# A change to a kernel

A Trainium2 kernel in Tile. Each change is traced through the code before it is run; then its result is given, and at the end why.

## The inputs

From the reference program:

~~~python
kernel_name = 'mk_gnn_preln_d1_gnn_r8_4bba0d'
~~~

The reference program's inputs, by name, type and shape:

~~~text
x: float32 [12500, 128]
src: int32 [400000]
dst: int32 [400000]
edge_attr_20: float32 [400000, 20]
edge_weight: float32 [400000]
L0_gnn_W_in2f: float32 [128, 128]
L0_gnn_W_f1: float32 [128, 20]
L0_gnn_b_f1: float32 [128]
L0_gnn_W_f2: float32 [128, 128]
L0_gnn_b_f2: float32 [128]
L0_gnn_W_o1: float32 [128, 128]
L0_gnn_b_o1: float32 [128]
L0_gnn_W_o2: float32 [128, 128]
L0_gnn_b_o2: float32 [128]
~~~

## The kernel

This version passes the check below. Parts that the changes do not touch are left out, as marked.

~~~python
import math
from contextlib import ExitStack
import concourse.bass as bass
import concourse.tile as tile
from concourse import mybir
from concourse._compat import with_exitstack
from concourse.masks import make_identity
F32 = mybir.dt.float32
BF = mybir.dt.bfloat16
I32 = mybir.dt.int32
F16 = mybir.dt.float16
U8 = mybir.dt.uint8
AF = mybir.ActivationFunctionType
ALU = mybir.AluOpType
AX = mybir.AxisListType
ET = mybir.EngineType
PSUM = bass.MemoryType.PSUM
P = 128
EPS = 1e-5
ALPHA, MU = 0.01, 2.5
ZS = MU * (1.0 - ALPHA) * math.sqrt(2.0)
GC = (1.0 - ALPHA) / ZS
LIN = ALPHA / GC
# ... lines 24 to 35 stand in the diff
SIGMA = 4.95
ROW = P + 1
BIG = 2047.0
ZP = 128
ROUND = 12582912.0
NOBIN_ROW = float(1 << 17)
@with_exitstack
def gnn_kernel(
    ctx: ExitStack,
    tc: tile.TileContext,
    x: bass.AP,
    src_row: bass.AP,
    src_col: bass.AP,
# ... lines 49 to 61 left out
):
    nc = tc.nc
    N, D = x.shape
    R, E = f_t.shape
    NT = E // P
    assert D == P and E % P == 0
    NB = (N + P - 1) // P
# ... lines 69 to 73 left out
    sups = chunks(NT, SUP)
    NS = len(sups)
    PER = SUP // GRP
    NG = (NT + GRP - 1) // GRP
    eps_of, left = [], NS
    for n in PARTS:
        n = min(n, left)
        if n:
            eps_of.append((NS - left, n))
            left -= n
    if left:
        eps_of[-1] = (eps_of[-1][0], eps_of[-1][1] + left)
    EPOCHS = len(eps_of)
    CAP, ZMIN = [], []
    for a, n in eps_of:
        last_groups = UNPAIRED / (SUP // GRP)
# ... lines 90 to 96 stand in the diff
        ZMIN.append(max(0, math.floor((n * SUP * P * P / N - dev) / ZP) * ZP) if len(ZMIN) < BUFS else 0)
    assert all(c <= CAP[k % BUFS] for k, c in enumerate(CAP)) and (EPOCHS - 1) // BUFS < GRP
    Q = [c // P for c in CAP]
    ROWS = 2 * max(Q)
    SPAN = [ROWS // q for q in Q]
    assert all(NB * c + P + max(CAP) + 2 * int(BIG) < NOBIN_ROW and c < BIG - 1 for c in CAP)
    const = ctx.enter_context(tc.tile_pool(name="const", bufs=1))
    dram = ctx.enter_context(tc.tile_pool(name="dram", bufs=1, space=bass.MemoryType.DRAM))
    HEAD = 4
    h_dram = dram.tile([N + P, 3 * D], BF, name="h_dram")
    h_head = dram.tile([HEAD * P, 3 * D], BF, name="h_head")
    rel_dram = dram.tile([1, E], U8, name="rel_dram")
    SPILL = P + int(BIG) + max(CAP)
    SPILLS = 2
    stores = [dram.tile([NB * CAP[k] + SPILLS * SPILL, ROW], F32, name=f"buf{k}") for k in range(min(BUFS, EPOCHS))]
    bufs = [stores[k % BUFS][0:NB * CAP[k], :] for k in range(EPOCHS)]
    wide = [stores[k % BUFS][0:NB * CAP[k] + SPILLS * SPILL, :] for k in range(EPOCHS)]
    tab = dram.tile([N + P, D], F32, name="tab")
    NEWS = 20
    BATCH = 6
    STACK = 6 * R
    w_parts = dram.tile([2 * (STACK + 3), P], BF, name="w_parts")
    f_parts = dram.tile([STACK * (NS - NEWS), SUP * P], BF, name="f_parts")
    ident = const.tile([P, P], F32, name="ident")
    eps = const.tile([P, 1], F32, name="eps")
    nc.vector.memset(eps, EPS)
    pcol = const.tile([P, 1], F32, name="pcol")
    nc.gpsimd.iota(pcol, pattern=[[0, 1]], base=0, channel_multiplier=1,
                   allow_small_or_imprecise_dtypes=True)
    prow = const.tile([P, 1], F32, name="prow")
# ... lines 127 to 141 left out
    ones_h = const.tile([P, P], F16, name="ones_h")
    rest_h = const.tile([P, P], F16, name="rest_h")
    assert NB % 2 == 0
    twos_h = const.tile([P, P], F16, name="twos_h")
    def early_constants():
        nc.vector.memset(onesb, 1.0)
        nc.vector.memset(ones_h, 1.0)
        nc.vector.tensor_copy(rest_h[:, :NB], irow[:, :NB])
        nc.vector.tensor_scalar(lift, ident, BIG, None, op0=ALU.mult)
        nc.vector.scalar_tensor_tensor(tri, irow, pcol, lift, op0=ALU.is_gt, op1=ALU.add)
# ... lines 152 to 158 left out
    EARLY = eps_of[-SENT_LAST][0]
    kept_tile = EARLY * SUP
    ix_kept = const.tile([P, NT - kept_tile], I32, name="ix_kept")
    kept_rows = dram.tile([P, NT - kept_tile, ROW], F32, name="kept_rows")
    assert NB <= 256
# ... lines 164 to 178 left out
    w1s = const.tile([P, P], BF, name="w1s")
    wls = const.tile([P, P], BF, name="wls")
# ... lines 181 to 183 left out
    drow = const.tile([P, SPILLS * EPOCHS], F32, name="drow")
    CB = 2
    zero = const.tile([ZP, CB * max(c - z for c, z in zip(CAP[:BUFS], ZMIN)) * ROW // ZP], F32, name="zero")
    cleans = [(b, n) for b, n in chunks(NB - 1, CB)] + [(NB - 1, 1)]
    def clear(k, c, engine):
        b, n = cleans[c]
        if b == NB - 1:
            m = CAP[k] * ROW // ZP
            rows = bufs[k][b * CAP[k]:(b + 1) * CAP[k], :].rearrange("(p s) r -> p (s r)", p=ZP)
# ... lines 193 to 195 left out
        m = (CAP[k] - ZMIN[k]) * ROW // ZP
        rows = bufs[k][b * CAP[k]:(b + n) * CAP[k], :].rearrange("(b c) r -> b c r", c=CAP[k])[:, ZMIN[k]:, :]
# ... lines 198 to 201 left out
    mv = const.tile([P, NB, 2], F32, name="mv")
    rstd = const.tile([P, NB], F32, name="rstd")
    down = const.tile([P, NB], F32, name="down")
    def stats(pool, b):
        st = pool.tile([P, 6], F32, name="st")
        nc.vector.bn_stats(st, x_sb[:, b, :])
        nc.vector.bn_aggr(mv[:, b, :], st)
    def deviations(a, b):
        nc.scalar.activation(rstd[:, a:b], mv[:, a:b, 1], AF.Sqrt, bias=eps)
        scaled_means(a, b)
    def scaled_means(a, b):
        nc.vector.reciprocal(rstd[:, a:b], rstd[:, a:b])
        nc.vector.scalar_tensor_tensor(down[:, a:b], mv[:, a:b, 0], -1.0, rstd[:, a:b], op0=ALU.mult, op1=ALU.mult)
    def rows_of_h(b, n, xn, xt, left, hs, psum):
        def scaled(a, m):
            for j in range(a, min(n, a + m)):
                nc.vector.tensor_scalar(xn[:, j], x_sb[:, b + j, :], rstd[:, b + j:b + j + 1], down[:, b + j:b + j + 1],
                                        op0=ALU.mult, op1=ALU.add)
# ... lines 220 to 223 left out
        def turned():
            pt = kept[0] = psum("pt")
            for j in range(n):
                nc.tensor.transpose(pt[:, j, :], xn[:, j], ident)
# ... lines 228 to 271 left out
    def half(unit, po, ge):
        w = width(unit)
        nc.tensor.matmul(po[:, :w], w_o1, agg[:, unit[0] * P:unit[0] * P + w], start=True, stop=True)
        nc.scalar.activation(ge[:, :w], po[:, :w], AF.Gelu, scale=ZS / LIN, bias=bz)
    def bent(unit, po, ge, sm):
        w = width(unit)
        nc.vector.tensor_add(sm[:, :w], po[:, :w], ge[:, :w])
# ... lines 279 to 289 left out
    with tc.tile_pool(name="ld", bufs=4) as ld, \
            tc.tile_pool(name="edge", bufs=2) as edge, \
            tc.tile_pool(name="cnt", bufs=3) as cnt, \
            tc.tile_pool(name="msg", bufs=9) as msg, \
            tc.tile_pool(name="row", bufs=4) as rowp, \
            tc.tile_pool(name="ps1", bufs=1, space=PSUM) as ps1, \
            tc.manual_schedule(engines={ET.PE, ET.DVE, ET.Activation, ET.SP}):
        marks = ps1.tile([P, GRP * P], F32, name="irow_ps")
# ... lines 298 to 301 left out
        fbufs = [ld.tile([P, SUP * P], F32, name=f"f{i}", bufs=1) for i in range(NF)]
        def fill(i, engine):
            engine.memset(fbufs[i], 1.0)
        FEW = 10 * SUP
        def parts_tile():
            return edge.tile([P, GRP, 3, D], BF, name="hs")
        early = (eps_of[0][1] + 3) * PER
        banks = ["pg0", "pg1"]
        pu_names = ["pu"]
        def bank(name):
            banks.append(banks.pop(0))
            return ps1.tile([P, GRP, P], F32, name=banks[-1])
# ... lines 314 to 316 left out
        def rounded(to, sf, between):
            nc.vector.tensor_scalar(between, sf, 1.0 / P, -(P - 1) / (2.0 * P), op0=ALU.mult, op1=ALU.add)
            nc.vector.tensor_scalar(between, between, ROUND, None, op0=ALU.add)
            nc.vector.tensor_scalar(to, between, -ROUND, None, op0=ALU.add)
        def head_of(c, bank=bank):
            a, n = c * CH, min(CH, NT - c * CH)
            s0, m = a // GRP, (n + GRP - 1) // GRP
            rw = rowp.tile([P, ROWS, ROW], F32, name="rw").rearrange("p q r -> p (q r)")
# ... lines 325 to 365 left out
            def limits():
                nc.vector.tensor_reduce(lh[:, 0, c:c + 1], rel, op=ALU.min, axis=AX.X)
                nc.vector.tensor_reduce(lh[:, 1, c:c + 1], rel, op=ALU.max, axis=AX.X)
            def bounded():
                most = edge.tile([1, 1], F32, name="most")
                nc.vector.tensor_reduce(most, base_f[:, :early], op=ALU.max, axis=AX.X)
# ... lines 372 to 375 left out
            def placed():
                nc.vector.scalar_tensor_tensor(lo_b[:, a + z:a + n], hi_b[:, a + z:a + n], -float(P), sf[:, z:],
                                               op0=ALU.mult, op1=ALU.add)
# ... lines 379 to 384 left out
        met = const.tile([P, 2 * MOST_PAIRS], F16, name="met")
        h_first = met.bitcast(BF)[:, :3 * D].rearrange("p (b k d) -> p b k d", b=1, k=3)
# ... lines 387 to 394 left out
        nc.sync.dma_start(fbufs[0][0:R, :], f_t[:, 0:SUP * P])
# ... lines 396 to 406 left out
        nc.gpsimd.dma_start(h_dram[NB * P:N + P, :], zero[:N + P - NB * P, 0:3 * D // 2].bitcast(BF))
# ... lines 408 to 427 left out
        flow, rest_of = [], list(range(EARLY, NS))
        start, gap = eps_of[1][0], (eps_of[5][0] - eps_of[1][0]) // (NS - EARLY)
        for s in range(EARLY):
            flow.append(s)
            if s >= start and (s - start) % gap == gap - 1 and rest_of:
                flow.append(rest_of.pop(0))
# ... lines 434 to 440 left out
        epoch = [k for k, (a, n) in enumerate(eps_of) for _ in range(n)]
        first = {a * PER: k for k, (a, n) in enumerate(eps_of)}
        loaded, onehot, bins_of, slots, hidden, taken = {}, {}, {}, {}, {}, {}
        paired, host, wanting, since_pair = {}, {}, [], 0
        ends_of = [(a + n) * PER - 1 for a, n in eps_of]
        for p, g in enumerate(seq):
            if g // PER >= EARLY:
                continue
            since_pair += 1
            if wanting and p >= wanting[0][0] + 5:
                host[g] = wanting.pop(0)[1]
                assert epoch[g // PER] == epoch[host[g] // PER]
            elif (since_pair >= (math.floor, math.ceil)[len(paired) % 2](EVERY[epoch[g // PER]])
                  and (epoch[g // PER] or p >= FIRST_PAIRED) and seq[p - 1] // PER < EARLY and g + UNPAIRED < ends_of[epoch[g // PER]]):
                paired[g] = len(paired)
                wanting.append((p, g))
# ... lines 457 to 466 stand in the diff
                return
            t0, nt = sups[s]
            e0, n = t0 * P, nt * P
            if place_of[s] >= NEWS:
                i = place_of[s] - NEWS
                whole = fbufs[(NEWS + i // 2) % NF].bitcast(BF)
                if i % 2 == 0 and i < 2 * NF:
                    nc.vector.memset(whole[96:P, :], 1.0)
                fb = whole[:, i % 2 * SUP * P:(i % 2 + 1) * SUP * P]
                r0 = (s - NEWS) * STACK
                nc.sync.dma_start(fb[0:STACK, :n], f_parts[r0:r0 + STACK, :n])
                loaded[s] = (fb,)
                targets(s)
# ... lines 480 to 486 left out
        def targets(s):
            t0, nt = sups[s]
            e0, n = t0 * P, nt * P
            rb = ld.tile([P, SUP * P], U8, name="rbc", bufs=3)
            nc.sync.dma_start(rb[:, :n], rel_dram[:, e0:e0 + n].to_broadcast([P, n]))
            loaded[s] += (rb,)
            if s < FEW // SUP:
# ... lines 494 to 496 left out
        def window(s):
            hw = ld.tile([P, PER, D], BF, name="hw")
# ... lines 499 to 505 left out
        def pick_part(g):
# ... lines 507 to 509 left out
            if i == 0:
                onehot[s] = edge.tile([P, SUP * P], BF, name="oh", bufs=3)
            o, n = i * GRP * P, groups[g][1] * P
            oh = onehot[s][:, o:o + n]
            if i == 1 and epoch[s] == 0 and s >= NEWS + 2:
                nc.vector.tensor_scalar(oh, loaded[s][1][:, o:o + n], prow, None, op0=ALU.is_equal)
                return
            nc.scalar.activation(oh, loaded[s][1][:, o:o + n], AF.Abs, bias=pneg if s < FEW // SUP else nrow)
            nc.scalar.activation(oh, oh, AF.Relu, scale=-1.0, bias=onesb[:, 0:1])
# ... lines 519 to 521 left out
        def tiles_of(k):
            g = eps_of[k][0] * PER
            return sum(groups[i][1] for i in range(g, min(g + eps_of[k][1] * PER, NG)))
        rings = [cnt.tile([P, n, NB], F16, name=f"so{i}", bufs=1) for i, n in enumerate((16, 9))]
        free = [0, 0]
        marked, doubled = {}, {}
        def ones_tile():
            return cnt.tile([P, 2 * GRP * P], F16, name="eo", bufs=2)
        def double(s, engine):
# ... lines 531 to 533 left out
            to = doubled[s] = cnt.tile([P, SUP, 2], F16, name="ed")
# ... lines 535 to 539 left out
        def mark_bins(s):
            t, n = sups[s]
            eo = ones_tile()[:, :SUP * NB].rearrange("p (j b) -> p j b", b=NB)
            es = cnt.tile([P, SUP // 2, NB], F16, name="es", bufs=1)
# ... lines 544 to 548 left out
            nc.vector.tensor_tensor(es[:, :m], eo[:, 0:2 * m:2], eo[:, 1:2 * m:2], op=ALU.add)
            marked[s] = (eo, es)
        def starts_tile():
            assert max(n for _, n in eps_of) * SUP <= GRP * P
            return cnt.tile([P, GRP * P], F32, name="hic", bufs=2)
        def places_of_counts(g, n):
            kept = s_of(g) >= EARLY
# ... lines 556 to 558 left out
        def bins(g):
# ... lines 560 to 565 left out
            if g in first:
                k = first[g]
                m = FEW if g == 0 else tiles_of(k)
                if s_of(g) < EARLY:
                    begins[k] = (t, starts_tile())
                else:
                    begins[k] = (t, cnt.tile([P, eps_of[k][1] * SUP], F32, name=f"hic{k}", bufs=1))
                nc.vector.tensor_scalar(begins[k][1][:, :m], hi_b[:, t:t + m], float(CAP[k]), -BIG, op0=ALU.mult, op1=ALU.add)
            k = epoch[s]
            assert n in (1, GRP) and (n == GRP or not (g in pair_no or g in host))
            own = marked[s][0][:, i * GRP:i * GRP + n]
            two = marked[s][1][:, i * GRP // 2:(i * GRP + n) // 2]
            ring, a, then = places_of_counts(g, 1 if g in pair_no or n == 1 else 3 if g in host else 2)
# ... lines 579 to 581 left out
            if g in pair_no:
                nc.vector.scalar_tensor_tensor(then, two[:, 0], 2.0, before, op0=ALU.mult, op1=ALU.add)
            elif n == 1:
                nc.vector.tensor_add(then, before, own[:, 0])
            else:
# ... lines 587 to 589 left out
                if g in host:
                    lot = cnt.tile([P, NB], F16, name="el")
# ... lines 592 to 594 left out
            if g == LATE_END:
                nc.vector.tensor_copy(so_end, then)
            bins_of[g] = (own, ring[:, a:a + 3], lot, then)
        def rows_of_bins(k):
            if row_of.get("k") != k:
                row_of["k"] = k
                nc.vector.tensor_scalar(bin_row, irow_ps[:, :NB], float(CAP[k]), -BIG, op0=ALU.mult, op1=ALU.add)
        bin_row, row_of = mv.rearrange("p b s -> p (b s)")[:, :NB], {}
        counts = {}
        def counts_bank():
            bank_of = ps1.tile([P, GRP * P], F32, name="pc")
            m = (GRP + 1) * NB
            return bank_of[:, :m].rearrange("p (j b) -> p j b", b=NB), bank_of[:, m:m + GRP + 1]
        def count(g):
# ... lines 609 to 612 left out
            pc, sl = counts_bank()
            def part(to, by, of, start=False, stop=False):
                nc.tensor.matmul(to, by, of, start=start, stop=stop, skip_group_check=True)
            if g in pair_no:
                part(pc[:, :n], tri2, own, start=True)
                part(pc[:, 1:n:2], twos_h, own[:, 0:n:2])
                part(pc[:, :n], ones_h, since[:, 0].unsqueeze(1).to_broadcast([P, n, NB]), stop=True)
            elif n == 1:
                part(pc[:, :n], tri, own, start=True)
                part(pc[:, :n], ones_h, since[:, 0:1], stop=True)
            else:
                part(pc[:, :n], tri, own, start=True)
                part(pc[:, 1:n:2], ones_h, own[:, 0:n:2])
                part(pc[:, :n].rearrange("p (u v) b -> p u v b", v=2), ones_h,
                     since[:, 0:2].unsqueeze(2).to_broadcast([P, 2, 2, NB]), stop=lot is None)
                if lot is not None:
                    part(pc[:, n], tri, lot)
                    part(pc[:, n], ones_h, since[:, 2], stop=True)
            counts[g] = pc, sl
            if g + 1 == BY:
                pt = ps1.tile([P, GRP * P], F32, name="ph")[:, :NB]
                nc.tensor.matmul(pt, ones_h, after, start=True, stop=True)
                mm = cnt.tile([P, 2], F32, name="mm")
                nc.vector.tensor_reduce(mm[:, 0:1], pt[:, :NB - 1], op=ALU.max, axis=AX.X)
                nc.vector.tensor_scalar(bad[:, 3:4], mm[:, 0:1], float(ZMIN[0]), None, op0=ALU.is_gt)
            if (g + 1 in first or g + 1 == NG) and g != LATE_END:
                limits_of(epoch[g // PER], after)
        def limits_of(k, after):
                pt = ps1.tile([P, GRP, P], F32, name="ph")[:, 0, :NB]
                nc.tensor.matmul(pt, ones_h, after, start=True, stop=True)
                mm = cnt.tile([P, 2], F32, name="mm")
                nc.vector.tensor_reduce(mm[:, 0:1], pt, op=ALU.max, axis=AX.X)
                nc.vector.tensor_reduce(mm[:, 1:2], pt[:, :NB - 1], op=ALU.min, axis=AX.X)
                i = 4 + 2 * k
                nc.vector.tensor_scalar(bad[:, i:i + 1], mm[:, 0:1], float(CAP[k]), None, op0=ALU.is_gt)
                nc.vector.tensor_scalar(bad[:, i + 1:i + 2], mm[:, 1:2], float(ZMIN[k]), None, op0=ALU.is_lt)
        def read(g):
# ... lines 650 to 652 left out
            pc, sl = counts.pop(g)
            nc.vector.tensor_reduce(sl[:, :n], pc[:, :n], op=ALU.max, axis=AX.X)
            slots[g] = sl
        def number(g):
# ... lines 657 to 660 left out
            if s_of(g) < EARLY:
                ix = cnt.tile([P, GRP + 1], I32, name="ix", bufs=12)
# ... lines 663 to 665 left out
            taken[g] = ix
            if g in pair_no:
                key = cnt.tile([P, GRP], F32, name="key") if g in paired else late_keys[:, late_pairs.index(g)]
                nc.vector.scalar_tensor_tensor(key, sl[:, :n], BIG + CAP[k] - 2, hic[:, t - t0:t - t0 + n],
                                               op0=ALU.min, op1=ALU.add)
                keys_of[g] = key
                if g not in paired:
                    nc.scalar.activation(ix[:, :2], key[:, :2], AF.Copy)
                return
            nc.vector.scalar_tensor_tensor(ix[:, :n], sl[:, :n], BIG + CAP[k] - 1, hic[:, t - t0:t - t0 + n],
                                           op0=ALU.min, op1=ALU.add)
            if g in host:
                nc.vector.scalar_tensor_tensor(ix[:, GRP:], sl[:, GRP:], BIG + CAP[k] - 1, left_of[host[g]][1],
# ... lines 679 to 685 stand in the diff
        def match(g):
            kt, key = matched[g], keys_of.pop(g)
            pp = edge.tile([P, 6 * P], F32, name="mt", bufs=2)
            o = 2 * pair_no[g]
            for i in range(2):
                nc.vector.scalar_tensor_tensor(pp[:, i * 2 * P:(i + 1) * 2 * P].rearrange("p (j e) -> p j e", j=2),
                                               kt[:, :2 * P].rearrange("p (j e) -> p j e", j=2), key[:, 2 + i:3 + i],
                                               onesb.unsqueeze(1).to_broadcast([P, 2, P]),
                                               op0=ALU.is_equal, op1=ALU.mult, accum_out=met[:, o + i:o + i + 1])
            matched[g] = (kt, pp)
        def rank_left(g):
            kt, i = matched[g][0], 2 * pair_no[g]
            at_ = kt[:, 2 * P:2 * P + 2]
            nc.tensor.matmul(at_, tri, met[:, i:i + 2], start=True, stop=False, skip_group_check=True)
            nc.tensor.matmul(at_[:, 1:2], ones_h, met[:, i:i + 1], start=False, stop=True, skip_group_check=True)
        def place_left(g):
            kt, pp = matched[g]
            at_ = cnt.tile([P, 2], F32, name="at")
            nc.vector.tensor_tensor(at_, spot, kt[:, 2 * P:2 * P + 2], op=ALU.subtract)
            nc.vector.tensor_tensor(pp[:, 4 * P:].rearrange("p (j e) -> p j e", j=2),
                                    irow_ps.unsqueeze(1).to_broadcast([P, 2, P]),
                                    at_.unsqueeze(2).to_broadcast([P, 2, P]), op=ALU.is_equal)
        left_at = {}
        def number_left(g):
            (po, at_), i = left_at.pop(g), SPILLS * epoch[s_of(g)] + pair_no[g] % SPILLS
            nc.vector.tensor_scalar(at_, po, NOBIN_ROW, drow[:, i:i + 1], op0=ALU.add, op1=ALU.min)
        def permute(g):
            pp, cd = matched.pop(g)[1], apart_of.pop(g)
            po = ps1.tile([P, GRP * P], F32, name="pt")
            for j in range(3):
                w = ROW + 1 if j == 2 else ROW
                for i in range(2):
                    o = (4 + i if j == 2 else 2 * i + j) * P
# ... lines 719 to 727 stand in the diff
            nc.scalar.activation(ms[:, 1::2, :], po[:, :o].rearrange("p (j r) -> p j r", j=2)[:, :, 0:ROW], AF.Copy)
            nc.scalar.activation(lt, po[:, o:o + ROW + 1], AF.Copy)
            left_of[g] = (lt[:, :ROW], at_)
        units_of = {}
        def new(g):
            return place_of[s_of(g)] >= NEWS
        def by_edge(g):
            return new(g) and s_of(g) < EARLY
        def hide(g):
            if g >= NG:
                return
            n = groups[g][1] * P
            o = g % PER * GRP * P
            pu = ps1.tile([P, GRP * P], F32, name=pu_names[0])
            pu_names.append(pu_names.pop(0))
            nc.tensor.matmul(pu[:, :n], w1s if new(g) else w_f1, loaded[g // PER][0][:, o:o + n], start=True, stop=True)
            units_of[g] = pu
        def bend(g):
# ... lines 746 to 748 left out
            ge = edge.tile([P, GRP * P], F32, name="ge")
            nc.scalar.activation(ge[:, :n], units_of[g][:, :n], AF.Gelu, scale=ZS)
            hidden[g] = ge
        def smooth(g):
# ... lines 753 to 758 left out
            sm = edge.tile([P, GRP * P], F32, name="sm", bufs=3)
            nc.vector.scalar_tensor_tensor(sm[:, :n], units_of.pop(g)[:, :n], LIN, hidden[g][:, :n],
                                           op0=ALU.mult, op1=ALU.add)
            hidden[g] = sm
        rows_of = {}
        def gather(g):
# ... lines 765 to 768 left out
            oh, hw = onehot[g // PER], loaded[g // PER][2]
            ph = ps1.tile([P, GRP * P], F32, name="ph")
            if by_edge(g):
                for j in range(groups[g][1]):
                    a = o + j * P
                    nc.tensor.matmul(ph[:, j * P:(j + 1) * P], oh[:3 * WIN, a:a + P], hw[:3 * WIN, g % PER, :],
# ... lines 775 to 777 left out
            if g // PER < FEW // SUP:
                for q in range(3):
                    nc.tensor.matmul(ph[:, :n], hw[:, q * D:(q + 1) * D], oh[:, o:o + n], start=(q == 0), stop=(q == 2))
            else:
                nc.tensor.matmul(ph[:, :n], hw[:3 * WIN, g % PER, :], oh[:3 * WIN, o:o + n], start=True, stop=True)
            rows_of[g] = ph
        def take(g):
# ... lines 785 to 787 left out
            hg = edge.tile([P, GRP * P], F32, name="hg")
# ... lines 789 to 798 left out
        def weigh(g):
# ... lines 800 to 802 left out
            pw = ps1.tile([P, GRP * P], F32, name="pw")
            pws[g] = pw
            if not new(g):
                nc.tensor.matmul(pw[:, :n], w_f2, hidden.pop(g)[:, :n], start=True, stop=True)
                return
            ge, fb, o = hidden.pop(g), loaded[g // PER][0], g % PER * GRP * P
            if not by_edge(g):
                nc.tensor.matmul(pw[:, :n], w_f2, ge[:, :n], start=True, stop=False)
                nc.tensor.matmul(pw[:, :n], wls, fb[:, o:o + n], start=False, stop=True)
                return
            for a in range(0, n, P):
                nc.tensor.matmul(pw[:, a:a + P], ge[:, a:a + P], w_f2, start=(a == 0), stop=False, skip_group_check=True)
            for a in range(0, n, P):
                nc.tensor.matmul(pw[:, a:a + P], fb[:, o + a:o + a + P], wls, start=False, stop=(a + P == n),
                                 skip_group_check=True)
        mixed = {}
        def mix(g):
# ... lines 820 to 822 left out
            if by_edge(g):
                t, n = groups[g]
                ms = msg.tile([P, GRP, ROW], F32, name="ms")
                pw, hg = pws.pop(g), rows_of.pop(g)
                if g in paired:
                    k = epoch[s_of(g)]
                    m, t0, hic = k // BUFS, *begins[k]
                    cd = msg.tile([P, 2, ROW + 1], F32, name="cd", bufs=2)
                    pw, hg = [v.rearrange("p (j f) -> p j f", f=P) for v in (pw, hg)]
                    nc.scalar.activation(taken[g][:, :2], keys_of[g][:, :2], AF.Copy)
                    nc.vector.tensor_tensor(cd[:, :, 0:P], pw[:, 2:], hg[:, 2:], op=ALU.mult)
                    nc.vector.tensor_tensor(ms[:, 0::2, 0:P], pw[:, :2], hg[:, :2], op=ALU.mult)
                    for to, a in ((cd, t + 2), (ms[:, 0::2], t)):
# ... lines 836 to 839 left out
                    nc.scalar.activation(cd[:, :, P + 1], hic[:, t + 2 - t0:t + 4 - t0], AF.Identity, bias=shift)
                    apart_of[g] = cd
                    mixed[g] = ms
                    return
                nc.vector.tensor_tensor(ms[:, :n, 0:P], pw.rearrange("p (j f) -> p j f", f=P)[:, :n],
# ... lines 845 to 848 left out
            mt = edge.tile([P, 6 * P], F32, name="mt", bufs=2)[:, :GRP * P]
# ... lines 850 to 853 left out
            nc.vector.scalar_tensor_tensor(mt[:, :n], pws.pop(g)[:, :n], b2, rows_of.pop(g)[:, :n],
                                           op0=ALU.add, op1=ALU.mult)
            mixed[g] = mt
        def turn(g):
# ... lines 858 to 860 left out
            pt = ps1.tile([P, GRP, P], F32, name="pt")
            mt = mixed.pop(g)
            for j in range(n):
                if s_of(g) < EARLY:
                    nc.tensor.transpose(pt[:, j, :], mt[:, j * P:(j + 1) * P], ident)
                else:
                    nc.tensor.matmul(pt[:, j, :], mt[:, j * P:(j + 1) * P], w_o1, start=True, stop=True)
            mixed[g] = pt
        def send(g):
# ... lines 870 to 873 left out
            ms = msg.tile([P, GRP, ROW], F32, name="ms")
            places_in(g, ms)
            pt = mixed.pop(g)
            for j in range(n):
                nc.scalar.activation(ms[:, j, 0:P], pt[:, j], AF.Copy, scale=w_sb[:, t + j:t + j + 1])
            if s_of(g) >= EARLY:
# ... lines 880 to 889 left out
        def scatter(g, ms):
            ix = taken.pop(g)
            if g in pair_no:
# ... lines 893 to 901 left out
        def scatter_rows(g, rows, ix):
                k = epoch[g // PER]
                i = nc.gpsimd.indirect_dma_start(
                    out=(wide if g in host or g in pair_no else bufs)[k][:, :],
                    out_offset=bass.IndirectOffsetOnAxis(ap=ix, axis=0), in_=rows, in_offset=None)
# ... lines 907 to 914 left out
        for k in range(EPOCHS):
            cs = list(range(-(-NB // SPAN[k])))
            order_of.append(cs if k < EPOCHS - 1 else cs[-1:] + cs[:-1])
        def behind(k, c, n):
            i = order_of[k].index(c) + n
            return order_of[k][i] if i < len(order_of[k]) else None
        def fetch(k, c):
# ... lines 922 to 925 left out
            rw = rowp.tile([P, ROWS, ROW], F32, name="rw")
            nc.sync.dma_start(rw[:, :n * Q[k]].rearrange("p (b q) r -> p b (q r)", b=n),
                              bufs[k][b * CAP[k]:(b + n) * CAP[k], :].rearrange("(b p q) r -> p b (q r)", b=n, p=P))
# ... lines 929 to 941 left out
        def add(k, b, q):
            g = b % GRP
            c, i = b // SPAN[k], b % SPAN[k]
            if q == 0 and g == 0:
                pgs[0] = bank("pg") if pu_names == ["pu"] else ps1.tile([P, GRP, P], F32, name="pg0")
# ... lines 947 to 953 left out
            if i == SPAN[k] - 1 or b == NB - 1:
                rows_in.pop(c), sel.pop(c)
                assert len(asked) == min(AHEAD, len(order_of[k]))
                fetch(k, behind(k, c, AHEAD))
            if g == GRP - 1 or b == NB - 1:
# ... lines 959 to 964 left out
                if k == EPOCHS - SENT_LAST - 1:
                    plain.append(dst)
# ... lines 967 to 969 left out
        def fold():
            dst = plain.pop(0)
            w = dst.shape[1]
            po = ps1.tile([P, GRP * P], F32, name=("pu", "ph")[len(folded) % 2])
            nc.tensor.matmul(po[:, :w], w_o1, dst, start=True, stop=True)
            nc.scalar.activation(dst, po[:, :w], AF.Copy)
            folded.append(w)
# ... lines 977 to 982 left out
        def ask(k, n):
            for c in order_of[k][len(asked):min(AHEAD, len(asked) + n)]:
                fetch(k, c)
                asked.append(c)
        def parts(upto):
            nonlocal done
            from_here = done
            while done < upto:
# ... lines 991 to 994 left out
                add(summing, b, q)
                done += 1
        LANDED = 7
        def times(k):
            if k <= EPOCHS - SENT_LAST - 1:
                return LANDED, LANDED + 1, LANDED + 2
            return (1, 1, 2) if k == EPOCHS - SENT_LAST else (0, 0, 0)
        def spilled(k):
            if k >= EPOCHS - SENT_LAST - 1:
# ... lines 1004 to 1006 left out
        def few_places():
            nc.vector.scalar_tensor_tensor(lo_b[:, 0:FEW], hi_b[:, 0:FEW], -float(P), ssf, op0=ALU.mult, op1=ALU.add)
        def other_starts():
            m = tiles_of(0)
            nc.vector.tensor_scalar(begins[0][1][:, FEW:m], hi_b[:, FEW:m], float(CAP[0]), -BIG, op0=ALU.mult, op1=ALU.add)
# ... lines 1012 to 1021 left out
        def single_bank(name):
            return ps1.tile([P, GRP, P], F32, name=name)
        onehot[0] = edge.tile([P, SUP * P], BF, name="oh", bufs=3)
        loaded[0] = (fbufs[0], None, h_first.rearrange("p b k d -> p (b k d)"))
        pu, pw, ph, pt = [ps1.tile([P, GRP * P], F32, name=name) for name in ("pu", "pw", "ph", "pt")]
        ge, hg = [edge.tile([P, GRP * P], F32, name=name) for name in ("ge", "hg")]
        sm = edge.tile([P, GRP * P], F32, name="sm", bufs=3)
        mt = edge.tile([P, 6 * P], F32, name="mt", bufs=2)[:, :GRP * P]
        ms = msg.tile([P, GRP, ROW], F32, name="ms")
        few = edge.tile([FEW, P], U8, name="few", bufs=1)
        rw = rowp.tile([P, ROWS, ROW], F32, name="rw")
        normed, turned, shorn, product, first_part, other_parts, first_copy, first_rest, *_ = rows_of_h(
            0, 1, *[rw[:, j * GRP:(j + 1) * GRP, 0:P] for j in range(3)], h_first,
            lambda name: {"pt": pt, "ph": ph}[name].rearrange("p (j e) -> p j e", j=GRP))
# ... lines 1036 to 1041 left out
        def bend_cut(o, w):
            nc.scalar.activation(ge[:, o:o + w], pu[:, o:o + w], AF.Gelu, scale=ZS)
        def smooth_cut(o, w):
            nc.vector.scalar_tensor_tensor(sm[:, o:o + w], pu[:, o:o + w], LIN, ge[:, o:o + w], op0=ALU.mult, op1=ALU.add)
# ... lines 1046 to 1135 left out
        rw = rowp.tile([P, ROWS, ROW], F32, name="rw")
# ... lines 1137 to 1173 left out
        def rows_unit(b, n):
            rw = rowp.tile([P, ROWS, ROW], F32, name="rw")
            between = rw[:, 0:GRP, 0:P]
            parts_of = rw[:, GRP:].rearrange("p q r -> p (q r)")[:, :GRP * 3 * D // 2].bitcast(BF)
            return dict(enumerate(rows_of_h(b, n, x_sb[:, b:b + n, :], between, between,
                                            parts_of.rearrange("p (n k d) -> p n k d", k=3, d=D),
                                            lambda name: single_bank({"pt": "pg0", "ph": "pg1"}[name]))))
        PIECE = 12
        timetable = []
        def due(t, f):
            timetable.append((t, len(timetable), f))
        DUE_BY = 3 * (eps_of[0][1] * PER - 13)
# ... lines 1186 to 1188 left out
        for i, (a, n) in enumerate(chunks(NB - HEAD, PIECE)):
            due(1 + i * LOADS, lambda a=a, n=n: old_piece(HEAD + a, n))
            for b in range(n):
                due(1 + LAG + i * LOADS + b * LOADS / PIECE, lambda b=HEAD + a + b: stats(edge, b))
# ... lines 1193 to 1199 left out
        held = [0] * (DUE_BY + 20)
# ... lines 1201 to 1225 left out
        slot = 0
# ... lines 1227 to 1237 left out
        def chores(g):
            nonlocal cleared, at_first, work, done, lo, hi, summing, spill, begun
            k = epoch[g // PER]
            g0, ng = eps_of[k][0] * PER, min(eps_of[k][1] * PER, NG - eps_of[k][0] * PER)
# ... lines 1242 to 1265 left out
            if i == begins_at:
                assert done == len(work)
# ... lines 1268 to 1280 left out
        def stacked_weights():
            W = rowp.tile([P, ROWS, P], F32, name="se", bufs=2).rearrange("p q r -> p (q r)")
            w1t, lin, r = [W[:, i * P:(i + 1) * P] for i in range(3)]
            three = [W[:, (3 + 2 * i) * P:(3 + 2 * i) * P + 3 * P // 2].bitcast(BF).rearrange("p (k f) -> p k f", k=3)
# ... lines 1285 to 1289 left out
            def for_pairs():
                nc.vector.scalar_tensor_tensor(tri2, irow_ps, pcol, tri, op0=ALU.is_gt, op1=ALU.add)
                nc.vector.memset(twos_h, 2.0)
                nc.vector.tensor_sub(rest_h, ones_h, tri)
                nc.vector.memset(shift, -NOBIN_ROW)
                for i in range(2):
                    nc.vector.tensor_scalar(spot[:, i:i + 1], pcol, float(i * P), None, op0=ALU.add)
                for i in range(SPILLS * EPOCHS):
                    past = NB * CAP[i // SPILLS] + i % SPILLS * SPILL
                    nc.vector.tensor_scalar(drow[:, i:i + 1], pcol, float(past), None, op0=ALU.add)
# ... lines 1300 to 1328 left out
        HALF = SUP * P // 2
        def splitting(s0, c, h, early_one):
            m, n = R * c, sups[s0 + c - 1][1] * P
            assert c == 1 or n == SUP * P
            w = min(HALF, n - h * HALF)
            box = {}
            def asked():
                if early_one:
                    W = rowp.tile([P, ROWS, P], F32, name="se", bufs=2).rearrange("p q r -> p (q r)")
                    box["f"], flat = W[:, 0:HALF], W[:, HALF:HALF + 3 * HALF // 2].bitcast(BF)
                else:
                    box["f"] = edge.tile([P, GRP * P], F32, name="sm", bufs=3)
# ... lines 1341 to 1344 left out
                e = s0 * SUP * P
# ... lines 1346 to 1363 left out
        for a, b in ((NEWS, EARLY), (EARLY, NS - 1), (NS - 1, NS)):
            for o, c in chunks(b - a, BATCH):
                for h in range(2):
                    blocks.append((2 * (place_of[a + o] - 3) - 12, a + o, c, h))
# ... lines 1368 to 1372 left out
        assert blocks[0][0] >= 14 and blocks[1][0] >= 19, blocks[:4]
        for at_step, s0, c, h in blocks:
            for i, f in enumerate(splitting(s0, c, h, at_step < eps_of[1][0] * PER - 8)):
                todo.setdefault(at_step + (0, 5, 6, 7, 8, 9)[i], []).append(f)
        for i, f in enumerate(stacked_weights()):
            todo.setdefault(10 + i, []).append(f)
        k = 0
        SOON, SLACK, AHEAD_FROM = 10, 40, 44
        for p in range(len(seq)):
            g = seq[p]
            s = g // PER
            if p == (FEW // SUP - 3) * PER:
                assert not opening
            if p % PER == 0:
                load(sup_at(p // PER + 3))
            if s < EARLY:
# ... lines 1389 to 1394 left out
            if p >= SLACK:
                if by_edge(g) and g not in paired:
                    send(g)
                if at(p - 1) in paired:
# ... lines 1399 to 1411 left out
            if at(p + 1) in paired:
                spread_keys(at(p + 1))
            mix(at(p + 1))
            if g in paired:
                permute(g)
            if at(p + 1) in paired:
# ... lines 1418 to 1434 left out
            if g in paired:
# ... lines 1436 to 1447 left out
            if p == eps_of[1][0] * PER:
                assert not timetable
# ... lines 1450 to 1453 left out
            if p > SLACK and at(p - 1) in paired:
# ... lines 1455 to 1458 left out
            if at(p + 1) in paired:
# ... lines 1460 to 1464 left out
            assert k == 0 or not timetable
        assert not todo and by_edge(seq[-1])
        pu_names[:] = ["pu"]
        wanted = units
        def homes():
# ... lines 1470 to 1480 left out
            for name in ("hg", "sm", "hg", "sm", "sm"):
                yield edge.tile([P, GRP * P], F32, name=name, bufs=3 if name == "sm" else 2)
            yield zero[:, 0:GRP * P]
            yield edge.tile([P, 6 * P], F32, name="mt", bufs=2)[:, :GRP * P]
        places = homes()
        rows_got = []
        def old(n):
            if n < len(wanted):
                xr = next(places).rearrange("p (b d) -> p b d", b=GRP)
                old_rows(wanted[n], xr, nc.sync)
                rows_got.append((wanted[n], xr))
        def biased(n):
            if 0 <= n < len(wanted):
                with_bias(*rows_got[n], nc.vector)
        back = {}
        def refill(g):
            if g < NG:
                t, n = groups[g]
# ... lines 1499 to 1505 stand in the diff
                    mixed[g] = back[g]
# ... lines 1507 to 1518 stand in the diff
            nc.vector.tensor_reduce(ends[:, 0:1], lh[:, 0], op=ALU.min, axis=AX.X)
            nc.vector.tensor_reduce(ends[:, 1:2], lh[:, 1], op=ALU.max, axis=AX.X)
            nc.vector.tensor_scalar(bad[:, 0:1], ends[:, 0:1], 0.0, None, op0=ALU.is_lt)
            nc.vector.tensor_scalar(bad[:, 1:2], ends[:, 1:2], float(WIN - 1), None, op0=ALU.is_gt)
            bs = const.tile([P, 1], F32, name="bs")
            nc.vector.tensor_reduce(bs, bad, op=ALU.add, axis=AX.X)
            pn = ps1.tile([P, GRP * P], F32, name="pc")[:, 0:1]
            nc.tensor.matmul(pn, onesb, bs, start=True, stop=True)
            nbad = const.tile([P, 1], I32, name="nbad")
            nc.vector.tensor_copy(nbad, pn)
            return nbad
        since, of_left, ranks = [so_end], {}, {}
        def count_left(g):
            i = late_pairs.index(g)
            so = rings[1][:, i % 8]
            rows_of_bins(epoch[s_of(g)])
            nc.vector.scalar_tensor_tensor(so, bin_row, left_of[g][1], since[0], op0=ALU.is_equal, op1=ALU.add)
            pc, _ = of_left[g] = counts_bank()
            pc = pc[:, 0]
            nc.tensor.matmul(pc, tri, so, start=True, stop=False, skip_group_check=True)
            nc.tensor.matmul(pc, rest_h, since[0], start=False, stop=True, skip_group_check=True)
            since[0] = so
        def place_of_left(g):
            k = epoch[s_of(g)]
            pc, sl = of_left.pop(g)
            nc.vector.tensor_reduce(sl[:, 0:1], pc[:, 0], op=ALU.max, axis=AX.X)
            ix = ranks[g] = cnt.tile([P, GRP + 1], I32, name="ix", bufs=12)
            nc.vector.scalar_tensor_tensor(ix[:, 0:1], sl[:, 0:1], BIG + CAP[k] - 1, left_of[g][1],
                                           op0=ALU.min, op1=ALU.add)
        g1 = EARLY * PER
        assert epoch[-1] // BUFS == GRP - 1 and (epoch[s_of(g1)] - 1) // BUFS != 1
# ... lines 1550 to 1552 left out
        for g in range(g1, NG):
            k = chores(g)
            refill(g + 4)
            if g + 2 in late_pairs:
                spread_keys(g + 2)
                match(g + 2)
            if g + 1 in late_pairs:
                permute(g + 1)
                take_pairs(g + 1)
            scatter(g, back.pop(g))
            if g - 3 in late_pairs:
                scatter_rows(g - 3, left_of.pop(g - 3)[0], ranks.pop(g - 3)[:, 0:1])
            parts(lo + (hi - lo) // 2)
            if g + 2 in late_pairs:
                rank_left(g + 2)
                place_left(g + 2)
            if g in late_pairs:
                number_left(g)
                count_left(g)
            parts(hi)
            if g - 1 in late_pairs:
                place_of_left(g - 1)
            if g == LATE_END:
                limits_of(epoch[s_of(g)], since[0])
                nbad = flag_formed()
            if g - g1 >= 2:
                old(g - g1 - 2)
            biased(g - g1 - 10)
        k = EPOCHS - 1
        parts(len(work))
        flag = nc.values_load(nbad[0:1, 0:1], min_val=0, max_val=P * 64)
        assert Q[k] == 1 and ROWS >= 3 * GRP
        thirds = {"rw": {}, "se": {}}
        own = marks_of(k)
        latest = {}
        def third(name, i, shape):
            if i % 3 == 0:
                latest[name] = rowp.tile(shape, F32, name=name, **({"bufs": 2} if name == "se" else {}))
            return latest[name][:, i % 3 * GRP:i % 3 * GRP + units[i][1]]
        def fetch_unit(i):
            if i < len(units):
                b, n, _ = units[i]
                rw = thirds["rw"][i] = third("rw", i, [P, ROWS, ROW])
                nc.sync.dma_start(rw, bufs[k][b * CAP[k]:(b + n) * CAP[k], :].rearrange("(b p) r -> p b r", p=P))
# ... lines 1597 to 1604 left out
        def summed_up(i):
            n, rw, se = units[i][1], thirds["rw"].pop(i), thirds["se"].pop(i)
            pg = ps1.tile([P, GRP, P], F32, name=("pg0", "pg1")[i % 2])
# ... lines 1608 to 1611 left out
        def bend_unit(i):
            w = width(units[i])
            ge = edge.tile([P, GRP * P], F32, name="ge")
            nc.scalar.activation(ge[:, :w], part_of(units[i]), AF.Gelu, scale=ZS / LIN, bias=bz)
            sm = bent_of[i] = edge.tile([P, SUP * P], BF, name="oh", bufs=3).bitcast(F32)
            engine = nc.gpsimd if units[i][1] == GRP else nc.vector
            engine.tensor_add(sm[:, :w], part_of(units[i]), ge[:, :w])
        def rest_unit(i):
            if 0 <= i < len(units):
                out_of[i] = ps1.tile([P, GRP, P], F32, name=("pu", "ph", "pw", "pt")[i % 4])
                rest(units[i], bent_of.pop(i), out_of[i])
        def store_unit(i):
# ... lines 1624 to 1626 left out
            assert was == unit
            ys = msg.tile([P, GRP, ROW], F32, name="ms")[:, :, 0:P]
# ... lines 1629 to 1639 left out
        for i in range(len(units)):
# ... lines 1641 to 1644 left out
            late_one = units[i][1] < GRP
            if not late_one:
# ... lines 1647 to 1650 left out
            if late_one:
# ... lines 1652 to 1655 left out
    with tc.If(flag > 0):
        with tc.tile_pool(name="gl", bufs=1) as gl, tc.tile_pool(name="gps", bufs=1, space=PSUM) as gps:
# ... lines 1658 to 1664 left out
            nc.vector.tensor_scalar(drop, pcol, float(N), None, op0=ALU.add)
            before = gl.tile([P, P], F32, name="before")
# ... lines 1667 to 1669 left out
            with tc.For_i(0, NT, 1) as t:
# ... lines 1671 to 1677 left out
                h3 = gl.tile([P, 3 * D], BF, name="gh3")
                nc.gpsimd.indirect_dma_start(
                    out=h3, out_offset=None, in_=h_dram[:, :],
                    in_offset=bass.IndirectOffsetOnAxis(ap=dc_i[:, 0:1], axis=0))
# ... lines 1682 to 1698 left out
                ge = gl.tile([P, P], F32, name="gge")
                nc.scalar.activation(ge, pu, AF.Gelu, scale=ZS)
                sm = gl.tile([P, P], F32, name="gsm")
                nc.vector.scalar_tensor_tensor(sm, pu, LIN, ge, op0=ALU.mult, op1=ALU.add)
                pw = gps.tile([P, P], F32, name="gpw")
                nc.tensor.matmul(pw, onesb[0:1], b2row, start=True, stop=False)
                nc.tensor.matmul(pw, sm, w_f2, start=False, stop=True)
                ms = gl.tile([P, P], F32, name="gms")
                nc.vector.tensor_mul(ms, pw, hg)
# ... lines 1708 to 1716 left out
                nc.gpsimd.indirect_dma_start(
                    out=tab[:, :], out_offset=bass.IndirectOffsetOnAxis(ap=ix[:, 0:1], axis=0),
                    in_=su, in_offset=None, compute_op=ALU.add)
            for b, n in chunks(NB, GRP):
                pt = gps.tile([P, GRP * P], F32, name="gpt")
                w = min(N, (b + n) * P) - b * P
                for j in range(n):
# ... lines 1724 to 1726 left out
                    nc.tensor.transpose(pt[:, j * P:j * P + rows], at[:rows], ident[:rows, :rows])
                nc.vector.tensor_copy(agg[:, b * P:b * P + w], pt[:, :w])
        with tc.tile_pool(name="gfin", bufs=1) as fin, tc.tile_pool(name="gfps", bufs=1, space=PSUM) as fps:
            for unit in units:
                xr, ys = fin.tile([P, GRP, P], F32, name="xr"), fin.tile([P, GRP, P], F32, name="ys")
                ge, sm = fin.tile([P, GRP * P], F32, name="fge"), fin.tile([P, GRP * P], F32, name="fsm")
# ... lines 1733 to 1735 left out
                half(unit, po, ge)
                bent(unit, po, ge, sm)
# ... lines 1738 to 1764 left out
def kernel(**inputs):
# ... lines 1766 to 1769 left out
    args = [nc.dram_tensor(k, v.shape, mybir.dt.from_np(v.dtype), kind="ExternalInput").ap()
            for k, v in arrays.items()]
    args.append(nc.dram_tensor("out_0", arrays["in_x"].shape, F32, kind="ExternalOutput").ap())
# ... lines 1773 to 1776 left out
~~~

## The check

Each version is built for the chip and then run in the instruction-level simulator with its race detector on. The run must end, and the outputs must be finite and agree with the reference within bounds. A version can fail by a data race, a semaphore race, a deadlock, NaN or inf, wrong values, a read of memory that it has not written, or a refusal by the build. The simulator fills memory that was never written with NaN and refuses most reads of bytes that still belong to an earlier tile. Tile gives a tile its slot at its first write; tiles of one tag take their slots in the order in which the code first writes them, while other ready work may be reordered; a deadlock over slots is found when the kernel is built.

## Change 1, to the kernel above

~~~diff
--- before.py
+++ after.py
@@ -24,12 +24,13 @@
 SUP = 8
 GRP = 4
 WIN = 42
-PARTS = (60, 58, 58, 58, 47, 37, 27, 23, 16, 7)
-EVERY = (4, 3, 3, 3, 3, 3, 3, 3)
+PARTS = (59, 58, 58, 58, 47, 37, 27, 24, 16, 7)
+EVERY = (3,) * 8
 UNPAIRED = 10
 MOST_PAIRS = 224
-FIRST_PAIRED = 80
-LATE_EVERY = 3
+FIRST_PAIRED = 50
+LATE_OF = 2, 3
+LATE_FREE = 6
 WIDER = 0.17
 SENT_LAST = 2
 BUFS = 3
@@ -90,7 +91,10 @@
         paired = n - last_groups if 0 < len(CAP) < len(eps_of) - 1 else 0
         if not CAP:
             paired = max(0, n - last_groups - FIRST_PAIRED / (SUP // GRP))
-        every = LATE_EVERY if len(CAP) >= len(eps_of) - SENT_LAST else EVERY[len(CAP)]
+        late_one = len(CAP) >= len(eps_of) - SENT_LAST
+        every = LATE_OF[1] / LATE_OF[0] if late_one else EVERY[len(CAP)]
+        if late_one and paired:
+            paired = n - LATE_FREE / (SUP // GRP)
         mean = (n + WIDER * paired / every) * SUP * P * P / N
         dev = SIGMA * math.sqrt((n + 2 * WIDER * paired / every) * SUP * P * P / N)
         CAP.append(math.ceil((mean + dev) / P) * P)
@@ -457,10 +461,11 @@
                 since_pair = 0
         assert not wanting
         LATE_END = eps_of[-1][0] * PER - 1
-        late_pairs = list(range(EARLY * PER + LATE_EVERY - 1, LATE_END - 3, LATE_EVERY))
+        late_pairs = [g for g in range(EARLY * PER + 2, LATE_END - 3) if (g - EARLY * PER) % LATE_OF[1] >= LATE_OF[1] - LATE_OF[0]]
         pair_no = {g: i for i, g in enumerate(list(paired) + late_pairs)}
         assert 2 * len(pair_no) <= met.shape[1]
-        late_keys = const.tile([P, len(late_pairs), GRP], F32, name="late_keys")
+        assert len(late_pairs) * GRP <= NB
+        late_keys = mv.rearrange("p b s -> p (b s)")[:, NB:NB + len(late_pairs) * GRP].rearrange("p (g j) -> p g j", j=GRP)
         so_end = const.tile([P, NB], F16, name="so_end")
         def load(s):
             if s >= NS:
@@ -679,7 +684,7 @@
                                                op0=ALU.min, op1=ALU.add)
         keys_of, left_of, matched, apart_of = {}, {}, {}, {}
         def spread_keys(g):
-            kt = ps1.tile([P, GRP * P], F32, name="pt")
+            kt = ps1.tile([P, GRP * P], F32, name="pt" if g in paired else "pw")
             for j in range(2):
                 nc.tensor.transpose(kt[:, j * P:(j + 1) * P], keys_of[g][:, j:j + 1].to_broadcast([P, P]), ident)
             matched[g] = kt
@@ -719,9 +724,17 @@
                     nc.tensor.matmul(po[:, j * (ROW + 1):j * (ROW + 1) + w], pp[:, o:o + P], cd[:, i, :w],
                                      start=(i == 0), stop=(i == 1))
             matched[g] = po
+        late_lefts = []
+        def late_left(g):
+            i = late_pairs.index(g) % LATE_LEFTS
+            if len(late_lefts) <= i // 3:
+                late_lefts.append(edge.tile([P, GRP * P], F32, name="ge"))
+            o = i % 3 * (ROW + 1)
+            return late_lefts[i // 3][:, o:o + ROW + 1]
+        LATE_LEFTS = 6
         def take_pairs(g):
             po, ms, k = matched.pop(g), mixed[g], epoch[s_of(g)]
-            lt = cnt.tile([P, ROW + 1], F32, name="lt", bufs=3)
+            lt = cnt.tile([P, ROW + 1], F32, name="lt", bufs=3) if g in paired else late_left(g)
             at_ = cnt.tile([P, 1], F32, name="lat")
             o = 2 * (ROW + 1)
             left_at[g] = (lt[:, ROW:], at_)
@@ -1499,7 +1512,8 @@
                 back[g] = msg.tile([P, GRP, ROW], F32, name="ms")
                 if g in pair_no:
                     t0, hic = begins[epoch[s_of(g)]]
-                    cd = apart_of[g] = msg.tile([P, 2, ROW + 1], F32, name="cd", bufs=2)
+                    cd = edge.tile([P, SUP * P], BF, name="oh", bufs=3).bitcast(F32)[:, :2 * (ROW + 1)]
+                    cd = apart_of[g] = cd.rearrange("p (j r) -> p j r", j=2)
                     nc.sync.dma_start(back[g][:, 0::2, :], kept_rows[:, t - kept_tile:t - kept_tile + 2, :])
                     nc.sync.dma_start(cd[:, :, 0:ROW], kept_rows[:, t - kept_tile + 2:t - kept_tile + 4, :])
                     nc.scalar.activation(cd[:, :, P + 1], hic[:, t + 2 - t0:t + 4 - t0], AF.Identity, bias=shift)
@@ -1507,12 +1521,12 @@
                     return
                 nc.sync.dma_start(back[g][:, :n, :], kept_rows[:, t - kept_tile:t - kept_tile + n, :])
         def flag_formed():
-            few_met = ps1.tile([P, GRP * P], F32, name="pc")[:, :2 * len(pair_no)]
-            nc.tensor.matmul(few_met, ones_h, met[:, :2 * len(pair_no)], start=True, stop=True)
-            sums = mv.rearrange("p b s -> p (b s)")[:, :len(pair_no)]
-            nc.vector.tensor_reduce(sums, few_met.rearrange("p (g i) -> p g i", i=2), op=ALU.add, axis=AX.X)
+            few_met = ps1.tile([P, GRP * P], F32, name="pc")[:, :len(pair_no)]
+            by_pair = met[:, :2 * len(pair_no)].rearrange("p (g i) -> p g i", i=2)
+            for i in range(2):
+                nc.tensor.matmul(few_met, ones_h, by_pair[:, :, i], start=(i == 0), stop=(i == 1))
             least_met = const.tile([P, 1], F32, name="least_met")
-            nc.vector.tensor_reduce(least_met, sums, op=ALU.min, axis=AX.X)
+            nc.vector.tensor_reduce(least_met, few_met, op=ALU.min, axis=AX.X)
             i = 4 + 2 * EPOCHS
             nc.vector.tensor_scalar(bad[:, i:i + 1], least_met, float(P), None, op0=ALU.is_lt)
             ends = const.tile([P, 2], F32, name="ends")
~~~

### Trace

1. The hunks, in order.
   - Constants: `PARTS` entry 0 goes 60→59 and entry 7 goes 23→24. `EVERY` becomes eight 3s, `FIRST_PAIRED` 50, `LATE_OF = 2, 3`, `LATE_FREE = 6`.
   - Capacity loop: the late `every` becomes 1.5, and late `paired` becomes `n - 3`.
   - `late_pairs` has a new rule, and `late_keys` moves from its own tile into the second half of `mv`.
   - `spread_keys`: late `kt` moves from PSUM tag `pt` to `pw`.
   - `late_left`: six left-over slots are held in two `ge` tiles.
   - `refill`: late `cd` moves from `msg` tag `cd` to `edge` tag `oh`.
   - `flag_formed`: the sum over the two columns is now two accumulating matmuls.

2. Epochs. The sum of `PARTS` is 391 before and after. Taking NS = 391, `EARLY` = 391 - 23 = 368, so `g1` = 736 and `LATE_END` = 384*2 - 1 = 767. The old `range(738, 764, 3)` gives 738, 741, ..., 762, nine pairs spaced three apart. The new rule keeps g - 736 in 2..27 with residue 1 or 2 mod 3: 738, 740, 741, 743, 744, ..., 761, 762, which is 17 pairs. Eight neighbouring couples now exist. NS is not printed, but residues 1 and 2 are adjacent for any NS.

3. Does `met` still hold all pairs? Each epoch admits about 2n - 11 groups: 57 in the first (from 50), 105 three times, then 83, 63, 43 and 37. One in three gives 19 + 105 + 28 + 21 + 15 + 13 = 201. With 17 late ones that is about 218, under `MOST_PAIRS` 224, and interleaving only delays pairs. The assert holds.

4. `late_keys` in `mv`: the view takes floats NB to NB + 68 of 2*NB, guarded by `len(late_pairs) * GRP <= NB`. `counts_bank` needs 5*NB + 5 <= 512, so NB is at most 101. `bin_row` is `[:, :NB]`, which is disjoint. `stats` writes of `mv` end with the timetable, asserted empty at `eps_of[1][0] * PER`, and the late groups enter `seq` only from there. `sums`, which used to overlap this area, is gone. Clean.

5. `kt` in `pw`: trip g runs `spread_keys(g + 2)`. The previous late `kt`, of g + 1, was last read by `place_left(g + 1)` in trip g - 1. `permute(g + 1)` uses `pt`, read by `take_pairs(g + 1)` at once. `number_left` reads `lt`, in SBUF, rather than `po`. No wait turns round here.

6. `late_left`: three slots of 130 floats are 390 <= 512. Pair i's slot returns at i + 6, nine groups later. Its last reader is `scatter_rows(g - 3, ...)`, four trips after the write. Two `ge` tiles fill both slots of the tag, and the next printed `ge` is in `bend_unit`, after the loop. The printed part of `homes` names only `hg`, `sm`, `zero` and `mt`; its earlier lines are left out.

7. `cd` in `oh`: 1024 BF elements are 512 floats, and 260 are used. In trip g, `refill(g + 4)` precedes `permute(g + 1)`, so groups g+1..g+4 are live. With residues 1, 2, 0, 1 that is three pairs against `bufs=3`. It fits. `mt` holds `pp` of g + 2 and g + 1 together, two slots for two tiles.

8. `flag_formed`: the columns number about 218, inside one bank. The first matmul starts and the second accumulates over the same columns. VectorE may read the single PSUM input. The arithmetic equals the old sum of both columns.

9. `pc` with neighbouring pairs. `count_left(g)` runs `pc, _ = of_left[g] = counts_bank()`, and `counts_bank` takes `ps1.tile([P, GRP * P], F32, name="pc")` from a pool with `bufs=1`. The readers are in `place_of_left`: `tensor_reduce(sl[:, 0:1], pc[:, 0], ...)` and the following read of `sl`, which lies in the same bank. The loop's order is `count_left(g)`, then `parts(hi)`, then `if g - 1 in late_pairs: place_of_left(g - 1)`.
   - Old trips: `count_left(741)` in trip 741, `place_of_left(741)` in 742, the next `count_left` in 744. The bank is always free.
   - New trips: trip 740 writes `pc` for 740. Trip 741 calls `count_left(741)`, whose first matmul needs the only `pc` slot while `place_of_left(740)` still stands later in the code.

10. Can the engines get past that point? PE and DVE are both in `manual_schedule`, so each keeps code order.
   - PE in trip 741: the `pc` matmul of 741, then the matmuls of `parts(hi)`.
   - DVE in trip 741: `so` for 741, the DVE work of `parts(hi)`, then the reduce for 740.
   - The PE matmul waits for the DVE reduce. If anything DVE does inside `parts(hi)` waits for a PE matmul of the same `parts(hi)`, the ring closes.

11. Does `parts(hi)` contain such work? `add` closes a bank at `if g == GRP - 1 or b == NB - 1`, and there the sums in `pg` go to `dst`. The evacuating lines are left out. The sums of successive epochs accumulate in SBUF, and GpSimd cannot touch PSUM, so an add by VectorE is the natural reader. That reader needs the bank's last matmul, issued in the same `add`. The selectors also rotate in `se` with `bufs=2`, whose slots are freed by PE matmuls.

12. How often does this fall in the second half of a trip? During epoch 8 the sums of epoch 7 run. With NB near 98 and Q near 3 there are about 290 items over about 32 groups, nine a trip and four or five in `parts(hi)`. A bank closes every 4*Q = 12 items. Each neighbouring couple meets a closing with chance near 0.4, and there are eight couples, so at least one is very likely to meet it. NB and Q here are estimates.

13. If no closing fell there, would the order alone be harmless? PE would stand until DVE reached the reduce, then go on, with correct values. So the failure rests on step 11's evacuation or selector slots, not on wrong data. No race follows, because the slot is granted only after release.

14. Weighing: the aliases and PSUM moves in steps 4 to 8 hold. The `pc` bank is claimed for g before g - 1 is read, with PE- and DVE-dependent summing work between. The forecast is a cyclic wait over the single `pc` slot, found when the kernel is built, first possible at groups 740/741.

Verdict before the run: it deadlocks (chance of passing: 17 in 100).

### Result

The version deadlocked.

~~~text
DeadlockException: Deadlock detected!
Tile rw_63753 (needed by I-63754, InstDMACopy from kernel.py::940) is waiting for a slot of tag 'rw' (without tag= or offset=, a tile's tag is its name) of pool 'row' (bufs=4); all of that tag's slots are held by rw_63543, rw_63545, rw_63651, rw_63699.
Tile pc_63748 (needed by I-63749, InstMatmult from kernel.py::1552) is waiting for a slot of tag 'pc' (without tag= or offset=, a tile's tag is its name) of pool 'ps1' (bufs=1); all of that tag's slots are held by pc_63707.
If the tiles on a line above must be live at the same time, raise bufs= for their tag or give some of them another tag.
  line 1787, in kernel: with tile.TileContext(nc) as tc:
~~~

## Trying a fix

Steps 9 and 10 found it: `pc_63748` waits for the one slot, held by `pc_63707`; `rw_63753` likely waits behind PE's stalled sums. A repair can put `place_of_left(g - 1)` before `count_left(g)` on DVE; moving it needs no second bank.

~~~diff
--- before.py
+++ after.py
@@ -1581,10 +1581,10 @@
                 rank_left(g + 2)
                 place_left(g + 2)
+            if g - 1 in late_pairs:
+                place_of_left(g - 1)
             if g in late_pairs:
                 number_left(g)
                 count_left(g)
             parts(hi)
-            if g - 1 in late_pairs:
-                place_of_left(g - 1)
             if g == LATE_END:
                 limits_of(epoch[s_of(g)], since[0])
~~~

Both reads of the bank of g - 1 now precede the matmuls of g in code, and no summing work stands between. The index still exists before `scatter_rows(g - 3, ...)` takes it two trips later. Its `lat` and `ix` tiles live no longer than before. The remaining risk is a hidden fault in the moved `ge` and `oh` tiles, since part of `homes` is left out, or in the pair limits; it weighs less than the clear order fault. Chance of passing: 80 in 100.

The patched version failed with a data race.

~~~text
RaceCondition: Single-core race (core 0)
WRITE(buf2_65) without proper synchronization with prior op WRITE(buf2_65) that updates DMASW4_49 to 5584, but this WRITE only waited on DMASW4_49 >= 5568. Both are SDMA packets (numbered per (queue, engine) ring, over the whole run, in the order their producers registered them): prior is packet #2788 on SWDGE queue 0 (qPoolDynamic) engine 8; current is packet #2794 on SWDGE queue 0 (qPoolDynamic) engine 8: same ring (engine 8), but no packet from #2788 up to (not including) #2794 carries DMB or WB, and a bit on the later packet itself orders nothing before it. Remedy: DMB or WB on the earlier [cut]
[cut]
~~~

### A second try, on top of the first

The deadlock is gone; a fault it hid now shows. Two writes of `buf2_65` lie six packets apart on engine 8, and the later waits only for `DMASW4_49` >= 5568, not 5584; the rest is cut. `buf2` likely stands for epoch 8. There, unneeded left-over rows go to `drow`, whose regions alternate by `pair_no[g] % SPILLS`. Pairs i and i + 2 share one: formerly six groups apart, with `LATE_OF` three, as 740 and 743. The left-over scatters then stand in trips 743 and 746, likely with no wait for the earlier one's full count before the later. `late_left` with six slots also drops the order that three `lt` slots gave. A repair must space or order reuse; `SPILLS = 4` restores six groups and mends `wide`, `stores` and `drow` together.

~~~diff
--- before.py
+++ after.py
@@ -112,5 +112,5 @@
     rel_dram = dram.tile([1, E], U8, name="rel_dram")
     SPILL = P + int(BIG) + max(CAP)
-    SPILLS = 2
+    SPILLS = 4
     stores = [dram.tile([NB * CAP[k] + SPILLS * SPILL, ROW], F32, name=f"buf{k}") for k in range(min(BUFS, EPOCHS))]
     bufs = [stores[k % BUFS][0:NB * CAP[k], :] for k in range(EPOCHS)]
~~~

Late left-over scatters that share a region now have six group scatters and three other left-over scatters between them, likely past the reuse of the eight software lanes. `drow` grows by 20 floats, less than the 36 that `late_keys` gave up, and its rows should stay under `NOBIN_ROW`. The risks are that left-out lines of `spilled` assume two regions, or that the order rested on `lt` alone. Chance of passing: 66 in 100.

The patched version passed the check.

The patched version passes and was not run on a chip. The move cures the deadlock and keeps the neighbours: the run with the move alone got past the build. The first try was wrong on one point. `ix` is now first written before `parts(hi)`, so it lives somewhat longer than before, within its 12 slots. For the second fault, the run confirms that wider spacing suffices, not the cause: the spill overlap and the reuse of the lanes rest on left-out lines. The three `lt` slots made the copy of pair i + 3 wait for the scatter of pair i. They gave by themselves no order between pairs i and i + 2, which shared a region. The last patch adds no wait either: a region still comes back after four pairs, and the order rests on the work between, so closer pairs could bring the race back. The price is two more spill regions per store, 20 columns of `drow` and an earlier wait on DVE. No further printed place shows the slip.

## Why change 1 failed

The release of a slot must not depend on work that stands, in its engine's order, behind the next claim on that slot. The rule comes from the code's order and the first message. Before the change, `LATE_EVERY = 3` kept late pairs apart, so the one `pc` bank was read before the next claim although the loop had the same order. Which DVE instruction of `parts(hi)` closes the ring is not printed.

The race has another rule. In one ring a later write is not ordered after an earlier write, so two DMAs that may write the same rows need a wait for the earlier one's full count, directly or through other work. With `% SPILLS` the dropped rows of two pairs can land in one region; before the change the late ones that shared it stood six groups apart, and work between them likely supplied the wait. With `SPILLS = 4` the pairs between use other regions, and the distance is six groups again. That these rows are the ones in the message is likely, not shown.

On a chip. The build stops while the instructions are being ordered, so no program exists and nothing reaches a chip.

The trace in hindsight. Step 9 decided it, with the single `pc` slot and the reader placed after the next claim; step 10 put the two engines in order around it. Steps 11 and 12 left the closing of the ring to left-out lines and to estimates of NB and Q. The first result settles that a ring closes, but names neither the DVE instruction nor the couple, so 740/741 stays a computed first possibility.

The trace did not look at the spill regions. Step 6 followed when a `late_left` slot is used again, but not the rows that its scatter writes. The race showed once the build got past the deadlock, and the patched version passes with four regions.

To carry over. When a change lets special groups become neighbours, check every `bufs=1` tile written in one trip and read in the next: on engines that keep code order, nothing that stands in front of its last reader may wait for work that the claiming engine does after the next group's first write. Placing the reader before the work that crosses the two engines in that trip is one way to ensure it. Then check each DRAM region that rotates by a group's number: closer groups come back to it sooner, and two DMAs that may write the same rows need an order between them, by a direct wait or through other work.
